# A change to a kernel

A Trainium2 kernel in raw Bass. Each change is traced through the code before it is run; then its result is given, and at the end why.

## The kernel

This version passes the check below. Parts that the changes do not touch are left out, as marked.

~~~python
import concourse.bass as bass
from concourse import mybir
from contextlib import ExitStack
def gnn_kernel(nc, x, src, dst, etype, ew, bases, w_comp, h_bias, W1, b1, out):
    f32, bf16, f16 = mybir.dt.float32, mybir.dt.bfloat16, mybir.dt.float16
    i32, u32, u16 = mybir.dt.int32, mybir.dt.uint32, mybir.dt.uint16
    ALU = mybir.AluOpType
    ACT = mybir.ActivationFunctionType
    AX = mybir.AxisListType
    P = 128
    N, D = x.shape
    E = src.shape[0]
    R, NB = w_comp.shape
    FT = D // P
    NT = -(-N // P)
    ROWS = [min(P, N - P * i) for i in range(NT)]
    GD = P // NB
    NG = -(-N // GD)
    TG = P // GD
    NGP = NT * TG
# ... lines 21 to 24 left out
    C0 = -(-T0 // P)
    T0P = T0 + UN
    CW = NT * GD
    EP, EC = 125, E // 125
    assert EP * EC == E
    PAD_DST = float(1 << 20)
    EPS = 1e-5
    PIECE = 256
    PIECES = NB * FT * D // PIECE
    assert PIECES % 2 == 0 and 1 + PIECES // 2 <= SURE
    LEAD = 3
    NPB = 4
    rec_d = nc.dram_tensor("edge_records", [E + P, 4], f32, kind="Internal").ap()
    tab0_d = nc.dram_tensor("rows_layer0", [N, D], f32, kind="Internal").ap()
    cum_d = nc.dram_tensor("running_counts", [T0 + 1, P, CW], u16, kind="Internal").ap()
    parts_d = nc.dram_tensor("bases_parts", [NB, P, 2 * FT * D], f16, kind="Internal").ap()
    wt_d = nc.dram_tensor("w1_transposed", [P, FT * D], f32, kind="Internal").ap()
    ctx = ExitStack()
    with ctx:
        def sb(name, shape, dt):
            return ctx.enter_context(nc.sbuf_tensor(name, shape, dt))
        def sem(name):
            return ctx.enter_context(nc.semaphore(name))
        Z = sb("Z", [P, NG, D], f32)
        gath = sb("gath", [P, UN, D], f32)
        base_ring = gath[:, :, :].rearrange("p k d -> p (k d)").bitcast(f16).rearrange(
            "p (r s f o) -> p r s f o", r=2, s=2, f=FT)
# ... lines 52 to 57 left out
        whole = chunk_data[:, 0:FT * D].rearrange("p (h n) -> p h n", h=2)
        raw = chunk_data[:, 0:(TG + 1) * CW].bitcast(u16).rearrange("p (r g c) -> p r g c", r=2, c=CW)
        w1t = chunk_data[:, FT * D:2 * FT * D].bitcast(f16).rearrange("p (s f o) -> p s f o", s=2, f=FT)
        gained = chunk_data[:, 2 * FT * D:2 * FT * D + NT * P // 2].bitcast(u16).rearrange("p (a d) -> p a d", a=NT)
        slots = sb("slots", [1, T0P], i32)
        ends = sb("ends", [1, NGP + 1], i32)
# ... lines 64 to 69 left out
        b1_t = snap[:, :, :, :].rearrange("p h k c -> p (h k c)").bitcast(f32)[:, 0:D]
        iota_b = sb("iota_b", [P, CW], bf16)
        ident = sb("ident", [P, P], f32)
        iota_f = sb("iota_f", [P, P], f32)
        ones = sb("ones", [P, P], f32)
        part_f = sb("part_f", [P, 1], f32)
# ... lines 76 to 78 left out
        mv = sb("mv", [P, NT, 2], f32)
        rstd = sb("rstd", [P, NT], f32)
        nmr = sb("nmr", [P, NT], f32)
        eps_t = sb("eps_t", [P, 1], f32)
# ... lines 83 to 91 left out
        SC_BASE, SC_W, SC_U, NSC = NGP, NGP + 1, NGP + 2, NGP + 3
# ... lines 93 to 96 left out
        scale, unscale = scale_i[:, :].bitcast(f32), unscale_i[:, :].bitcast(f32)
        m_g = sb("m_g", [P, TG], f32)
        unscale_g = bound[:, 0:NGP]
        unscale_n = sb("unscale_n", [P, NT], f32)
# ... lines 101 to 113 stand in the diff
            late_at[0] += words(dt, n)
            assert late_at[0] <= NG * D
            return flat[:, a:late_at[0]].bitcast(dt)
        x_sb = early(f32, NT * D).rearrange("p (t d) -> p t d", t=NT)
        w_sb = early(f32, FT * D).rearrange("p (c i) -> p c i", c=FT)
        wt_sb = early(f32, FT * D).rearrange("p (f o) -> p f o", f=FT)
        iota_i = early(i32, CW)
        e_src, e_dst, e_typ, e_nxt = (early(i32, EC)[0:EP, :] for _ in range(4))
        e_wt = early(f32, EC)[0:EP, :]
        rec = early(f32, EC * 4)[0:EP, :].rearrange("p (c k) -> p c k", k=4)
        past = early(f32, 4)
        viol = early(f32, EC)[0:EP, :]
        viol_s = early(f32, 1)[0:EP, :]
        t_i = early(i32, EC)[0:EP, :]
        ga, gb = (early(bf16, EC)[0:EP, :] for _ in range(2))
        flat_ga, flat_gb = (early(bf16, n * EC)[0:EP, :] for n in (NT, TG))
        oh_ga, oh_gb = (a.rearrange("p (a c) -> p a c", c=EC) for a in (flat_ga, flat_gb))
        pm_i = early(i32, 4)
        pm_f = early(f32, 4)
        squares = early(f32, FT * D)
        b_row = early(f32, D)[0:1, :]
        m_j, m_a = (early(f32, n) for n in (TG, NT))
# ... lines 136 to 144 stand in the diff
        so_rec = early(f32, 4)[0:EP, :]
        so_dst = early(i32, 1)[0:EP, :]
        so_grp = early(f32, 1)[0:EP, :]
        so_oh = early(f32, NGP)[0:EP, :]
        so_prod = early(f32, NGP)[0:EP, :]
        so_posf = early(f32, 1)[0:EP, :]
# ... lines 151 to 160 stand in the diff
        MID_AT = -(-late_at[0] // D) * D
        late_at[0] = MID_AT
        offs = late(u32, C0)
        gsc = late(f32, C0)
        padr = late(f32, C0 * P * 4).rearrange("p (c e k) -> p c e k", c=C0, k=4)
        blk_i = late(i32, 1)
        part_of = late(u32, T0P)
        tile_of = late(f32, T0P)
        outside = late(f32, T0P)
        blk = late(f32, 1)
        wc = late(f32, NB)
        wbm = late(f32, 4)
        wblk = late(f32, 4 * NB).rearrange("p (t b) -> p t b", t=4)
        PS = ctx.enter_context(nc.psum_tensor("PS", [P, 8, D], f32))
        iota_ps = PS[:, 7, 0:GD]
# ... lines 176 to 178 left out
        s_xin = sem("s_xin")
        s_win = sem("s_win")
# ... lines 181 to 185 left out
        s_ident = sem("s_ident")
# ... lines 187 to 189 left out
        s_cnt = sem("s_cnt")
        s_flag = sem("s_flag")
        s_deg = sem("s_deg")
        s_deg_sqrt = sem("s_deg_sqrt")
# ... lines 194 to 199 stand in the diff
        s_sq0 = sem("s_sq0")
        s_sq_zero = sem("s_sq_zero")
        s_piece = sem("s_piece")
        s_brow = sem("s_brow")
# ... lines 204 to 217 left out
        s_tb = sem("s_tb")
        s_oht = sem("s_oht")
        s_types = sem("s_types")
        s_look = sem("s_look")
        s_adx = sem("s_adx")
        s_val = sem("s_val")
        s_wparts = sem("s_wparts")
        s_stat0 = sem("s_stat0")
        s_sd0 = sem("s_sd0")
        s_nmr0 = sem("s_nmr0")
        s_h0 = sem("s_h0")
        s_tab0 = sem("s_tab0")
        s_wtr = sem("s_wtr")
        s_wev = sem("s_wev")
        s_wt_out = sem("s_wt_out")
        s_zero_src = sem("s_zero_src")
        s_zero_dma = sem("s_zero_dma")
# ... lines 235 to 284 left out
        s_out = sem("s_out")
        PASSES = [list(range(i, min(i + 4, NT))) for i in range(0, NT, 4)]
        GROUPS = [list(range(TG * i, min(TG * (i + 1), NG))) for i in range(NT)]
# ... lines 288 to 296 stand in the diff
        def counts_of(j, s=0):
            home = Z[:, TG * (j // 2) + SLOT_H:TG * (j // 2) + TG, :].rearrange("p s d -> p (s d)").bitcast(f16)
            at = NT * P * (2 * (j % 2) + s)
            return home[:, at:at + NT * P].rearrange("p (a d) -> p a d", a=NT)
        def parts(i, k, s):
            return nslot(i, k).bitcast(f16)[:, D * s:D * (s + 1)]
        def zparts(g, s):
            return Z[:, g, :].bitcast(f16)[:, D * s:D * (s + 1)]
# ... lines 305 to 324 left out
        def kept(p, c):
            tiles, ops = PASSES[p], []
            if all(r == P for r in (ROWS[i] for i in tiles)):
                there = Z[:, TG * tiles[0]:TG * (tiles[-1] + 1), :].rearrange("p (t s) d -> p t (s d)", s=TG)
                at = D * SLOT_XT + P * c
                return [(there[:, :, at:at + P], PS[:, c, 0:P * len(tiles)].rearrange("p (t n) -> p t n", n=P))]
            for k, i in enumerate(tiles):
                ops.append((nslot(i, SLOT_XT)[:, P * c:P * c + ROWS[i]], PS[:, c, P * k:P * k + ROWS[i]]))
# ... lines 333 to 338 left out
        def _(sp):
# ... lines 340 to 342 left out
            sp.dma_start(e_nxt[EP - 1:EP, 0:EC - 1], dst[1 + (EP - 1) * EC:E].rearrange("(p c) -> p c", p=1)).then_inc(s_edges, 16)
# ... lines 344 to 346 left out
            full = N // P
            sp.dma_start(x_sb[:, 0:full, :], x[0:full * P, :].rearrange("(t p) d -> p t d", p=P)).then_inc(s_xin, 16)
            sp.dma_start(x_sb[0:ROWS[-1], full, :], x[full * P:N, :]).then_inc(s_xin, 16)
            for t in range(4):
                sp.dma_start(wc[R * t:R * (t + 1), :], w_comp[:, :]).then_inc(s_wc, 16)
            sp.dma_start(w_sb, W1.rearrange("(c p) i -> p c i", p=P)).then_inc(s_win, 16)
            sp.dma_start(b_row, b1.rearrange("(p d) -> p d", p=1)).then_inc(s_brow, 16)
            sp.wait_ge(s_rec, 5)
# ... lines 355 to 366 stand in the diff
            sp.wait_ge(s_zero_src, 1)
            sp.dma_start(cum_d[0, :, :], snap[:, 0, 0, :]).then_inc(s_zero_dma, 16)
            def zero(a, b):
# ... lines 370 to 380 stand in the diff
                    if n is not None:
                        if h or not isinstance(n, int):
                            sp.wait_ge(s_sq, n + h)
# ... lines 384 to 409 left out
            def load_whole(n):
                for h in range(2):
# ... lines 412 to 414 left out
                    if n < NB:
                        sp.dma_start(there.rearrange("p (f o) -> p f o", o=D),
                                     bases[n, P * FT // 2 * h:P * FT // 2 * (h + 1), :].rearrange("(f p) o -> p f o", p=P)
                                     ).then_inc(s_whole[h], 16)
                    else:
                        sp.dma_start(there, wt_d[:, FT * D // 2 * h:FT * D // 2 * (h + 1)]).then_inc(s_whole[h], 16)
# ... lines 421 to 425 left out
            sp.dma_start(hb_t, h_bias.rearrange("(p d) -> p d", p=1).to_broadcast([P, D])).then_inc(s_bias, 16)
            sp.dma_start(b1_t, b1.rearrange("(p d) -> p d", p=1).to_broadcast([P, D])).then_inc(s_bias, 16)
# ... lines 428 to 442 left out
            for p, tiles in enumerate(PASSES):
                for b in range(NB if p else 0):
                    sp.wait_ge(s_base_used, n - 1)
                    if b == 1:
                        for i in PASSES[p - 1]:
                            sp.dma_start(nslot(i, SLOT_X)[0:ROWS[i], :], x[P * i:P * i + ROWS[i], :]).then_inc(s_xre[i], 16)
# ... lines 449 to 460 left out
            for i in PASSES[-1]:
                sp.dma_start(nslot(i, SLOT_X)[0:ROWS[i], :], x[P * i:P * i + ROWS[i], :]).then_inc(s_xre[i], 16)
            for i in range(NT):
                sp.wait_ge(s_res, i + 1)
                sp.dma_start(out[P * i:P * i + ROWS[i], :], nslot(i, SLOT_X1)[0:ROWS[i], :]).then_inc(s_out, 16)
            sp.wait_ge(s_out, 16 * NT)
        @block.gpsimd
        def _(pool):
# ... lines 469 to 473 left out
            pool.wait_ge(s_ident, 1)
            nc.gpsimd.tensor_copy(expand, ident[:, :].unsqueeze(2).to_broadcast([P, P, R])).then_inc(s_expand, 1)
# ... lines 476 to 486 left out
            pool.wait_ge(s_offs, 1)
            for c in range(C0):
                pool.indirect_dma_start(
                    out=padr[:, c, :, :].rearrange("p e k -> p (e k)"), out_offset=None, in_=rec_d[:, :],
# ... lines 491 to 498 stand in the diff
                h = k // HALF
                if k % HALF == 0:
                    pool.wait_ge(s_staged, h + 1 if i is None else i * 2 + (h + 1))
                if i is not None:
                    pool.wait_ge(s_mm, (i - 1) * UN + (k + 1))
                    pool.nop(nofuse=True)
                pool.indirect_dma_start(
# ... lines 506 to 511 stand in the diff
                for k in range(UN):
                    gather(k, i)
            bodies = bodies_of(pool)
# ... lines 515 to 519 left out
            for i in range(NT):
                xs = nslot(i, SLOT_X)[0:ROWS[i], :]
                pool.wait_ge(s_xre[i], 16)
                nc.gpsimd.tensor_tensor(xs, xs, hb_t[0:ROWS[i], :], ALU.add).then_inc(s_xb, 1)
        @block.scalar
        def _(act):
# ... lines 526 to 531 stand in the diff
            act.wait_ge(s_win, 16)
            for k, a, r in ((SQ_EW, e_wt, EP), (SQ_WC, wc, P), (SQ_W, w_sb.rearrange("p c i -> p (c i)"), P), (SQ_B, b_row, 1)):
# ... lines 534 to 566 stand in the diff
                for k in range(UN):
                    h = k // HALF
                    if k or i is not None:
                        act.wait_ge(s_counted, t0 + k)
# ... lines 571 to 574 left out
                    nc.scalar.copy(snap[:, h, k % HALF, :], PS[:, 6, 0:CW]).then_inc(s_snap, 1)
                    if k % HALF == 1:
                        for q in range(HALF * h, HALF * h + HALF):
                            act.wait_ge(s_gathered[q], before + 16)
                        nc.scalar.copy(stage[:, h, :], src0[:, bass.ds(t0 + (UN + HALF * h), HALF)]).then_inc(s_staged, 1)
# ... lines 580 to 594 left out
            def back(g):
                act.wait_ge(s_zt, g + 1)
                nc.scalar.activation(zparts(g, 0), PS[:, zbank(g), :], ACT.Copy, scale=scale[:, g:g + 1]).then_inc(s_zhi, 1)
            def split(n):
                for h in range(2):
                    act.wait_ge(s_whole[h], 16 * (n + 1))
                    if n < NB:
# ... lines 602 to 604 left out
                        there, col = base_ring[:, n % 2, 0, FT // 2 * h:FT // 2 * (h + 1), :], SC_BASE
                    else:
                        there, col = w1t[:, 0, FT // 2 * h:FT // 2 * (h + 1), :], SC_W
                    nc.scalar.activation(there.rearrange("p f o -> p (f o)"), whole[:, h, :], ACT.Copy,
                                         scale=scale[:, col:col + 1]).then_inc(s_whi, 1)
            def keep(p):
                act.wait_ge(s_base_used, NB * (p + 1))
                for c in range(1, FT, 2):
                    for there, here in kept(p, c):
                        last = nc.scalar.activation(there, here, ACT.Copy, scale=unscale[:, SC_BASE:SC_BASE + 1])
                    last.then_inc(s_accfree[1], 1)
            def turned_h(i):
                r = ROWS[i]
                act.wait_ge(s_htr, i + 1)
                nc.scalar.copy(parts(i, SLOT_HT, 0).rearrange("p (f n) -> p f n", f=FT)[:, :, 0:r],
                               PS[:, 6, :].rearrange("p (f n) -> p f n", f=FT)[:, :, 0:r]).then_inc(s_hhi, 1)
            def scaled_u(i):
                r = ROWS[i]
                act.wait_ge(s_ub, i + 1)
                nc.scalar.activation(parts(i, SLOT_U, 0)[0:r, :], nslot(i, SLOT_H)[0:r, :], ACT.Copy,
                                     scale=dis_up[0:r, i:i + 1]).then_inc(s_uhi, 1)
            def normalise(i):
                r = ROWS[i]
                act.wait_ge(s_stat1, i + 1)
                nc.scalar.activation(rstd[0:r, i:i + 1], mv[0:r, i, 1:2], ACT.Sqrt, bias=eps_t[0:r, :]).then_inc(s_sd1, 1)
                act.wait_ge(s_nmr1, i + 1)
                nc.scalar.activation(nslot(i, SLOT_H)[0:r, :], nslot(i, SLOT_X1)[0:r, :], ACT.Relu,
                                     bias=nmr[0:r, i:i + 1], scale=rstd[0:r, i:i + 1]).then_inc(s_h1, 1)
# ... lines 633 to 639 left out
            nc.scalar.activation(dis[:, :], dis[:, :], ACT.Sqrt).then_inc(s_deg_sqrt, 1)
# ... lines 641 to 661 left out
            for i in range(NT):
                r = ROWS[i]
# ... lines 664 to 666 left out
                nc.scalar.activation(gath[0:r, i % UN, :], PS[0:r, FBANK[i], :], ACT.Relu,
                                     scale=dis[0:r, i:i + 1]).then_inc(s_relu, 1)
        @block.vector
        def _(dve):
            v = nc.vector
            chain = [0]
            def link(ins):
                ins.then_inc(s_link, 1)
                chain[0] += 1
                dve.wait_ge(s_link, chain[0])
            v.memset(e_nxt, 1 << 20).then_inc(s_fill, 1)
            v.memset(ones[:, :], 1.0)
            v.memset(eps_t[:, :], EPS)
            v.memset(snap[:, :, :, :], 0).then_inc(s_zero_src, 1)
            v.memset(mv[:, :, :], 0.0)
# ... lines 682 to 686 left out
            link(v.tensor_copy(part_f[:, :], part_i[:, :]))
            v.tensor_scalar(ident[:, :], iota_f[:, :], part_f[:, :], None, ALU.is_equal).then_inc(s_ident, 1)
            v.tensor_copy(iota_ps, iota_f[:, 0:GD])
# ... lines 690 to 692 left out
            v.tensor_scalar(m_j, iota_f[:, 0:TG], pm_f[:, 0:1], None, ALU.is_equal)
            link(v.tensor_scalar(m_a, iota_f[:, 0:NT], pm_f[:, 1:2], None, ALU.is_equal))
            link(v.tensor_scalar(pm_i[:, 2:3], part_i[:, :], 4, None, ALU.logical_shift_right))
            link(v.tensor_copy(pm_f[:, 2:3], pm_i[:, 2:3]))
            v.tensor_scalar(m_g[:, :], iota_f[:, 0:TG], pm_f[:, 2:3], None, ALU.is_equal)
# ... lines 698 to 702 left out
            for a in range(NT):
                v.tensor_scalar(oh_ga[:, a, :], ga, float(a), None, ALU.is_equal).then_inc(s_ohg, 1)
            for b in range(TG):
                v.tensor_scalar(oh_gb[:, b, :], gb, float(b), None, ALU.is_equal).then_inc(s_ohg, 1)
            link(v.tensor_tensor(viol, e_dst, e_nxt, ALU.is_gt))
            link(v.reduce_sum(viol_s, viol, AX.X))
            K = NT * TG
            dve.wait_ge(s_cnt_part, 1)
            link(v.tensor_tensor(tmp_g[0:K], PS[0:K, 0, 0:TG * TG].rearrange("p (b j) -> p b j", j=TG),
                                 m_j[0:K, :].unsqueeze(1).to_broadcast([K, TG, TG]), ALU.mult))
            link(v.reduce_sum(prt_g[0:K, :], tmp_g[0:K], AX.X))
            v.tensor_tensor(exp_g[0:K, :].rearrange("p (a b) -> p a b", a=NT),
                            prt_g[0:K, :].unsqueeze(1).to_broadcast([K, NT, TG]),
                            m_a[0:K, :].unsqueeze(2).to_broadcast([K, NT, TG]), ALU.mult).then_inc(s_exp, 1)
            dve.wait_ge(s_cnt, 1)
            v.tensor_scalar(flag[0:1, :], PS[0:1, 1, NGP:NGP + 1], 1.0, None, ALU.min).then_inc(s_flag, 1)
            link(v.tensor_copy(cnt, PS[:, 1, 0:NGP]))
            v.tensor_tensor(bound[:, 0:NGP], cnt, cnt, ALU.mult)
            def chunks(cnt_, nch_, nch_i_, kend_, dD_, n):
                link(v.tensor_scalar(nch_i_, cnt_, float(P - 1), None, ALU.add))
                link(v.tensor_scalar(nch_i_, nch_i_, 7, None, ALU.logical_shift_right))
                link(v.tensor_copy(nch_, nch_i_))
                v.scalar_tensor_tensor(dD_, nch_, -float(P), cnt_, ALU.mult, ALU.add)
                link(v.tensor_tensor_scan(kend_, ones[:, 0:n], nch_, 0.0, ALU.mult, ALU.add))
            chunks(cnt, nch, nch_i, kend, dD, NGP)
            link(v.tensor_tensor_scan(cum, ones[:, 0:NGP], cnt, 0.0, ALU.mult, ALU.add))
            link(v.tensor_scalar(bodies_t[0:1, :], kend[0:1, NG - 1:NG], float(UN - 1), None, ALU.add))
            v.tensor_scalar(bodies_t[0:1, :], bodies_t[0:1, :], UN.bit_length() - 1, None,
                            ALU.logical_shift_right).then_inc(s_bodies, 1)
# ... lines 732 to 748 stand in the diff
                v.tensor_scalar(tri, iota_f[:, :], part_f[:, :], None, ALU.is_gt)
                dve.wait_ge(s_rec, 5)
                with dve.Fori(0, EC) as j:
                    dve.wait_ge(s_so_out, j * 16)
# ... lines 753 to 760 left out
                    v.tensor_scalar(so_oh, iota_f[0:EP, 0:NGP], so_grp, None, ALU.is_equal).then_inc(s_so_oh, 1)
                    dve.wait_ge(s_so_mm, j + 1)
                    v.tensor_tensor(so_prod, PS[0:EP, 2, 0:NGP], so_oh, ALU.mult).then_inc(s_so_v, 1)
                    v.tensor_tensor(so_next[0:1, :], PS[0:1, 3, 0:NGP], so_next[0:1, :], ALU.add).then_inc(s_so_v, 1)
                    dve.wait_ge(s_so_v, j * 7 + 6)
# ... lines 766 to 777 stand in the diff
            link(v.scalar_tensor_tensor(rel, blk, -float(R), part_f[:, :], ALU.mult, ALU.add))
            link(v.tensor_scalar(wbm, iota_f[:, 0:4], blk, None, ALU.is_equal))
            link(v.tensor_tensor(wblk, wc.unsqueeze(1).to_broadcast([P, 4, NB]),
                                 wbm.unsqueeze(2).to_broadcast([P, 4, NB]), ALU.mult))
            for s in range(3):
                part = wparts[:, s, :].rearrange("p (t b) -> p t b", b=NB)
                if s < 2:
                    link(v.tensor_copy(part, wblk))
# ... lines 786 to 796 stand in the diff
            for c in range(C0):
                v.tensor_copy(typ16[:, c, :], padr[:, c, :, 2]).then_inc(s_ploc, 1)
            for c in range(C0):
# ... lines 800 to 803 left out
                v.tensor_copy(wtT[:, P * c:P * c + P], PS[:, bank, 2 * P:3 * P])
                v.tensor_copy(src0[:, P * c:P * c + n], PS[:, bank, P:P + n]).then_inc(s_pev, 1)
            dve.wait_ge(s_pev, C0)
            link(v.tensor_scalar(part_of, src0, P - 1, None, ALU.bitwise_and))
            link(v.tensor_scalar(negr, part_of, -1.0, None, ALU.mult))
            link(v.tensor_scalar(part_of, src0, 7, None, ALU.logical_shift_right))
            link(v.tensor_copy(tile_of, part_of))
            link(v.tensor_scalar(outside, dloc0, GD - 0.5, 1024.0, ALU.is_gt, ALU.mult))
            link(v.scalar_tensor_tensor(adx, tile_of, float(GD), dloc0, ALU.mult, ALU.add))
            v.tensor_tensor(adx, adx, outside, ALU.add).then_inc(s_adx, 1)
            dve.wait_ge(s_adx, 1)
            def value(q):
                dve.wait_ge(s_look, q + 1)
                v.tensor_tensor(val_v[:, 16 * q:16 * q + 16, :],
                                PS[:, 4 + q % 2, 0:16 * NB].rearrange("p (t b) -> p t b", b=NB),
# ... lines 819 to 828 stand in the diff
            def col(tab, t):
                return tab[:, t:t + 1] if isinstance(t, int) else tab[:, bass.ds(t, 1)]
            def select(k, t):
                v.tensor_scalar(oh_ad[:, k % 4, :], iota_b[:, :], col(adx, t), None, ALU.is_equal)
                vals = val[:, t * NB:t * NB + NB] if isinstance(t, int) else val[:, bass.ds(t * NB, NB)]
                v.scalar_tensor_tensor(
                    sel[:, k % 4, :].rearrange("p (b d) -> p b d", b=NB), iota_ps.unsqueeze(1).to_broadcast([P, NB, GD]),
                    col(dloc0, t), vals.unsqueeze(2).to_broadcast([P, NB, GD]), ALU.is_equal, ALU.mult
# ... lines 837 to 842 stand in the diff
                v.tensor_scalar(sq_diag[0:NSQ, :], ident[0:NSQ, 0:NSQ], sq_max[0:NSQ, :], None, ALU.mult).then_inc(s_sqd[n], 1)
                dve.wait_ge(s_sqall[n], 1)
                link(v.tensor_copy(sq_all[:, :], PS[:, 5, 0:NSQ]))
            def powers(a, b):
# ... lines 847 to 849 left out
                link(v.tensor_scalar(he, he, 3.0, None, ALU.add))
                link(v.tensor_scalar(he, he, 1, None, ALU.logical_shift_right))
                v.tensor_scalar(sc, he, -1.0, 127.0 + 79.0, ALU.mult, ALU.add)
                link(v.tensor_scalar(us, he, 127.0 - 79.0, None, ALU.add))
                v.tensor_scalar(sc, sc, 23, None, ALU.logical_shift_left)
                link(v.tensor_scalar(us, us, 23, None, ALU.logical_shift_left))
            HH = 1.001 * D
            largest(0)
            link(v.tensor_scalar(sq_max[:, :], sq_all[:, SQ_EW:SQ_EW + 1], sq_all[:, SQ_WC:SQ_WC + 1], HH, ALU.mult, ALU.mult))
            link(v.tensor_scalar(bound[:, 0:NGP], bound[:, 0:NGP], sq_max[:, :], None, ALU.mult))
            powers(0, NGP)
            link(v.tensor_tensor(unscale_g[:, :].rearrange("p (i j) -> p i j", j=TG),
# ... lines 862 to 868 stand in the diff
                for k in range(UN):
                    if k or i is not None:
                        dve.wait_ge(s_counted, t0 + k)
                    select(k + LEAD, t0 + (k + LEAD))
                    if k == 0:
                        row = nc.values_load_multi_w_load_instructions(
                            slots[0:1, bass.ds(t0, UN)], engines=bass.OrderedEngineSet([dve.engine]),
                            min_val=0, max_val=NG - 1,
                            skip_runtime_bounds_check_because="the table's values are clamped to the last slot")[1]
# ... lines 878 to 881 left out
                    v.tensor_tensor(z, z, PS[:, k % NPB, :], ALU.add).then_inc(s_added, 1)
# ... lines 883 to 889 left out
            def matrices():
                v.tensor_reduce(sq[:, SQ_BASE:SQ_BASE + 1], sq_piece[:, :], AX.X, ALU.max).then_inc(s_base_sq, 1)
# ... lines 892 to 894 left out
                link(v.scalar_tensor_tensor(bound[:, SC_U:SC_U + 1], sq_all[:, SQ_W:SQ_W + 1], HH, sq_all[:, SQ_B:SQ_B + 1],
                                            ALU.mult, ALU.add))
                link(v.tensor_scalar(bound[:, SC_U:SC_U + 1], bound[:, SC_U:SC_U + 1], 2.0, None, ALU.mult))
                powers(NGP, NSC)
                v.memset(sq_max[:, :], 0.0).then_inc(s_scale[1], 1)
            def back(g):
                dve.wait_ge(s_zhi, g + 1)
                v.scalar_tensor_tensor(zparts(g, 1), PS[:, zbank(g), :], scale[:, g:g + 1], zparts(g, 0),
                                       ALU.mult, ALU.subtract).then_inc(s_zlo, 1)
            def split(n):
                ring, col = (base_ring[:, n % 2], SC_BASE) if n < NB else (w1t, SC_W)
                for h in range(2):
                    dve.wait_ge(s_whi, 2 * n + h + 1)
                    hi, lo = (ring[:, s, FT // 2 * h:FT // 2 * (h + 1), :].rearrange("p f o -> p (f o)") for s in range(2))
                    v.scalar_tensor_tensor(lo, whole[:, h, :], scale[:, col:col + 1], hi, ALU.mult, ALU.subtract
                                           ).then_inc(s_wlo, 1)
            def keep(p):
                dve.wait_ge(s_base_used, NB * (p + 1))
                for c in range(0, FT, 2):
                    for there, here in kept(p, c):
                        last = v.tensor_scalar(there, here, unscale[:, SC_BASE:SC_BASE + 1], None, ALU.mult)
                    last.then_inc(s_accfree[0], 1)
            def moments(i):
                r = ROWS[i]
# ... lines 919 to 921 left out
                v.scalar_tensor_tensor(x1, PS[0:r, 6, :], unscale_n[0:r, i:i + 1], nslot(i, SLOT_X)[0:r, :],
                                       ALU.mult, ALU.add).then_inc(s_x1, 1)
# ... lines 924 to 926 left out
                v.bn_aggr(mv[0:r, i, :], stats[0:r, :]).then_inc(s_stat1, 1)
                dve.wait_ge(s_sd1, i + 1)
                v.reciprocal(rstd[0:r, i:i + 1], rstd[0:r, i:i + 1]).then_inc(s_rcp1, 1)
                dve.wait_ge(s_rcp1, i + 1)
                v.scalar_tensor_tensor(nmr[0:r, i:i + 1], mv[0:r, i, 0:1], -1.0, rstd[0:r, i:i + 1],
                                       ALU.mult, ALU.mult).then_inc(s_nmr1, 1)
            def turned_h(i):
                r = ROWS[i]
                hi, lo = (parts(i, SLOT_HT, s).rearrange("p (f n) -> p f n", f=FT)[:, :, 0:r] for s in range(2))
                dve.wait_ge(s_hhi, i + 1)
                v.tensor_tensor(lo, PS[:, 6, :].rearrange("p (f n) -> p f n", f=FT)[:, :, 0:r], hi,
                                ALU.subtract).then_inc(s_hlo, 1)
            def add_b(i):
                r = ROWS[i]
                dve.wait_ge(s_u, i + 1)
                v.scalar_tensor_tensor(nslot(i, SLOT_H)[0:r, :], PS[0:r, 7, :], unscale[0:r, SC_W:SC_W + 1], b1_t[0:r, :],
                                       ALU.mult, ALU.add).then_inc(s_ub, 1)
            def scale_u(i):
                r = ROWS[i]
                dve.wait_ge(s_uhi, i + 1)
                v.scalar_tensor_tensor(parts(i, SLOT_U, 1)[0:r, :], nslot(i, SLOT_H)[0:r, :], dis_up[0:r, i:i + 1],
                                       parts(i, SLOT_U, 0)[0:r, :], ALU.mult, ALU.subtract).then_inc(s_uev, 1)
            def counts(j):
                n = len(GROUPS[j])
                dve.wait_ge(s_raw[j % 2], raw_done(j))
                def gain(there):
                    return v.tensor_tensor(there[:, :, 0:GD * n].rearrange("p a (g d) -> p g a d", g=n),
                                           raw[:, j % 2, 1:n + 1, :].rearrange("p g (a d) -> p g a d", a=NT),
                                           raw[:, j % 2, 0:n, :].rearrange("p g (a d) -> p g a d", a=NT),
                                           ALU.subtract)
                def own(s):
                    there = counts_of(j, s)[:, j, 0:GD * n]
                    v.tensor_tensor(there, there, ident[:, 0:GD * n], ALU.add).then_inc(s_counts, 1)
                gain(counts_of(j)).then_inc(s_split, 1)
                with dve.If(big > 0):
# ... lines 962 to 964 left out
                    v.tensor_tensor(counts_of(j, 1)[:, :, 0:GD * n], gained[:, :, 0:GD * n], counts_of(j)[:, :, 0:GD * n],
                                    ALU.subtract).then_inc(s_rest, 1)
# ... lines 967 to 978 left out
            link(v.tensor_reduce(sq_max[:, :], PS[:, 6, 0:CW], AX.X, ALU.max))
            link(v.reduce_sum(dis[:, :], PS[:, 6, 0:CW].rearrange("p (a d) -> p a d", a=NT), AX.X))
            v.tensor_scalar(dis[:, :], dis[:, :], 1.0, None, ALU.add).then_inc(s_deg, 1)
            dve.wait_ge(s_deg_sqrt, 1)
            link(v.reciprocal(dis[:, :], dis[:, :]))
            link(v.tensor_scalar(dis_up[:, :], dis[:, :], scale[:, SC_U:SC_U + 1], None, ALU.mult))
            v.tensor_scalar(dis[:, :], dis[:, :], unscale[:, SC_U:SC_U + 1], None, ALU.mult).then_inc(s_dis, 1)
            dve.wait_ge(s_big_t, 1)
            link(v.tensor_reduce(sq_diag[0:1, 0:1], PS[0:1, 7, 0:P], AX.X, ALU.max))
# ... lines 988 to 1015 left out
            for i in range(NT):
                r = ROWS[i]
                x1 = nslot(i, SLOT_X1)[0:r, :]
                dve.wait_ge(s_relu, i + 1)
                v.tensor_tensor(x1, gath[0:r, i % UN, :], x1, ALU.add).then_inc(s_res, 1)
        @block.tensor
        def _(pe):
            mm, tr = nc.tensor.matmul, nc.tensor.transpose
            pe.wait_ge(s_ohg, NT + TG)
            K = NT * TG
            for j in range(EC // TG):
                st = EC // TG
                last = mm(PS[0:K, 0, 0:TG * TG], flat_ga[:, j::st], flat_gb[:, j::st], start=(j == 0), stop=(j == st - 1))
            last.then_inc(s_cnt_part, 1)
# ... lines 1030 to 1035 stand in the diff
                with pe.Fori(0, EC) as j:
                    pe.wait_ge(s_so_oh, j + 1)
# ... lines 1038 to 1055 stand in the diff
                if c >= 2:
                    pe.wait_ge(s_pev, c - 1)
                for at, field in enumerate((1, 0, 3)):
                    last = tr(PS[:, 2 + c % 2, P * at:P * (at + 1)], padr[:, c, :, field], ident[:, :])
                last.then_inc(s_ptr, 1)
            pe.wait_ge(s_pev, C0)
# ... lines 1062 to 1072 stand in the diff
                pe.wait_ge(s_oht, q + 1)
                if q >= 2:
                    pe.wait_ge(s_val, q - 1)
                for j in range(4):
                    for s in range(3):
                        last = mm(PS[:, 4 + q % 2, 4 * NB * j:4 * NB * (j + 1)], oh_t[:, q % 2, P * j:P * (j + 1)],
# ... lines 1079 to 1087 stand in the diff
                    pe.wait_ge(s_gathered[k], 16)
                    pe.wait_ge(s_selected, k + 1)
                    if k >= NPB:
                        pe.wait_ge(s_added, k - NPB + 1)
# ... lines 1092 to 1095 left out
                mm(PS[:, k % NPB, :], sel[:, k % 4, :], gath[:, k, :], start=True, stop=True).then_inc(s_mm, 1)
# ... lines 1097 to 1104 left out
                mm(PS[:, 6, 0:CW], oh_r[:, k % 4, :], oh_ad[:, k % 4, :], start=first, stop=True,
                   skip_group_check=not first).then_inc(s_counted, 1)
            pe.wait_ge(s_val, VG)
            def largest(n):
                tr(PS[0:NSQ, 4, 0:P], sq[:, :], ident[:, :]).then_inc(s_sqt[n], 1)
                pe.wait_ge(s_sqd[n], 1)
                mm(PS[:, 5, 0:NSQ], ones[0:NSQ, :], sq_diag[0:NSQ, :], start=True, stop=True).then_inc(s_sqall[n], 1)
# ... lines 1112 to 1123 left out
            def turn(g):
                if zbank_before(g):
                    pe.wait_ge(s_zlo, zbank_before(g))
                for f in range(FT):
                    last = tr(PS[:, zbank(g), P * f:P * (f + 1)], Z[:, g, P * f:P * (f + 1)], ident[:, :])
                last.then_inc(s_zt, 1)
            def turn_x(i):
                r = ROWS[i]
# ... lines 1132 to 1136 left out
                for f in range(FT):
                    last = tr(PS[0:r, 6, P * f:P * (f + 1)], nslot(i, SLOT_XT)[:, P * f:P * f + r], ident[:, :])
                last.then_inc(s_xtr, 1)
            def turn_h(i):
                r = ROWS[i]
                pe.wait_ge(s_h1, i + 1)
                for f in range(FT):
                    last = tr(PS[:, 6, P * f:P * f + r], nslot(i, SLOT_H)[0:r, P * f:P * (f + 1)], ident[0:r, 0:r])
                last.then_inc(s_htr, 1)
            def project(i):
                r = ROWS[i]
# ... lines 1148 to 1152 left out
                for f in range(FT):
                    for s, q in ((0, 0), (0, 1), (1, 0)):
                        last = mm(PS[0:r, 7, :], parts(i, SLOT_HT, s)[:, P * f:P * f + r], w1t[:, q, f, :],
                                  start=(f == s == q == 0), stop=(f == FT - 1 and s == 1))
                last.then_inc(s_u, 1)
# ... lines 1158 to 1164 left out
            tr(PS[0:1, 7, 0:P], sq_max[:, :], ident[:, :]).then_inc(s_big_t, 1)
# ... lines 1166 to 1168 left out
            for p, tiles in enumerate(PASSES):
# ... lines 1170 to 1172 left out
                for b in range(NB):
# ... lines 1174 to 1177 left out
                    for c in range(FT):
                        if p and b == 0:
                            pe.wait_ge(s_accfree[c % 2], 2 * (p - 1) + c // 2 + 1)
                        for f in range(FT):
                            at = P * f + GD * b
                            for s, q in ((0, 0), (0, 1), (1, 0)):
                                zs = Z[:, gs[0]:gs[-1] + 1, :].rearrange("p g d -> p (g d)").bitcast(f16).rearrange(
                                    "p (g n) -> p g n", n=2 * D)[:, :, D * q + at:D * q + at + GD]
                                last = mm(PS[:, c, 0:nodes], base_ring[:, n % 2, s, f, P * c:P * (c + 1)], zs,
# ... lines 1187 to 1189 left out
                    last.then_inc(s_base_used, 1)
# ... lines 1191 to 1251 left out
~~~

## The check

Each version is built for the chip and then run in the instruction-level simulator with its race detector on. The run must end, and the outputs must be finite and agree with the reference within bounds. A version can fail by a data race, a semaphore race, a deadlock, NaN or inf, wrong values, a read of memory that it has not written, or a refusal by the build. The simulator fills memory that was never written with NaN and refuses most reads of bytes that still belong to an earlier tile.

## Change 1, to the kernel above

~~~diff
--- before.py
+++ after.py
@@ -101,13 +101,14 @@
         dis_up = sb("dis_up", [P, NT], f32)
         bodies_t = sb("bodies_t", [1, 1], i32)
         flat = Z[:, :, :].rearrange("p g d -> p (g d)")
-        early_at, late_at = [0], [64 * D]
+        LATE_AT = 60 * D
+        early_at, late_at = [0], [LATE_AT]
         def words(dt, n):
             return n if dt in (f32, i32, u32) else -(-n // 2)
         def early(dt, n):
             a = early_at[0]
             early_at[0] += words(dt, n)
-            assert early_at[0] <= 64 * D
+            assert early_at[0] <= LATE_AT
             return flat[:, a:early_at[0]].bitcast(dt)
         def late(dt, n):
             a = late_at[0]
@@ -136,9 +137,10 @@
         tmp_g = early(f32, TG * TG).rearrange("p (b j) -> p b j", b=TG)
         prt_g = early(f32, TG)
         exp_g = early(f32, NGP)
-        cnt, cum, nch, kend, dD, le, junk = (early(f32, NGP) for _ in range(7))
+        cnt, cum, nch, kend, dD = (early(f32, NGP) for _ in range(5))
+        le, junk = (early(f32, C0 * NGP).rearrange("p (c g) -> p c g", c=C0) for _ in range(2))
         nch_i = early(i32, NGP)
-        tt = early(f32, 1)
+        tt = early(f32, C0)
         gt = early(f32, C0)
         oacc = early(f32, C0)
         tri = early(f32, P)
@@ -151,10 +153,12 @@
         so_pos = early(u32, 1)[0:EP, :]
         so_next = early(f32, NGP)
         EARLY_END = early_at[0]
-        wtT = late(f32, C0 * P)
         typ16 = late(bf16, C0 * P).rearrange("p (c e) -> p c e", c=C0)
         expand = late(bf16, P * R).rearrange("p (t r) -> p t r", r=R)
-        types_b = late(bf16, 2 * 4 * P).rearrange("p (s c) -> p s c", s=2)
+        LOOK_AT = -(-late_at[0] // D) * D
+        late_at[0] = LOOK_AT
+        wtT = late(f32, C0 * P)
+        types_b = late(bf16, 3 * 4 * P).rearrange("p (s c) -> p s c", s=3)
         oh_t = late(bf16, 2 * 4 * P).rearrange("p (s c) -> p s c", s=2)
         rel = late(f32, 1)
         wparts = late(bf16, 3 * 4 * NB).rearrange("p (s n) -> p s n", s=3)
@@ -194,6 +198,7 @@
         s_dis = sem("s_dis")
         s_bodies = sem("s_bodies")
         s_offs = sem("s_offs")
+        s_table = sem("s_table")
         s_slot_ps = sem("s_slot_ps")
         s_slots = sem("s_slots")
         s_sq = sem("s_sq")
@@ -288,9 +293,10 @@
         VG = T0P // 16
         assert VG * 16 == T0P
         HALF = UN // 2
-        LATE_AT = 64 * D
+        XEARLY = 6
+        LN_AT = NT - XEARLY + 1
         ZPOOL = -(-EARLY_END // D) * D
-        ZDMA = ZPOOL // D * 5 // 8 * D
+        ZDMA = (NT + 2 * FT) * D
         SLOT_X1, SLOT_U, SLOT_H, SLOT_HT, SLOT_X, SLOT_XT = range(6)
         def nslot(i, k):
             return Z[:, TG * i + k, :]
@@ -355,12 +361,8 @@
             sp.dma_start(rec_d[0:E, :].rearrange("(p c) k -> p (c k)", p=EP),
                          rec.rearrange("p c k -> p (c k)")).then_inc(s_rec_out, 16)
             sp.dma_start(rec_d[E:E + P, :], past).then_inc(s_rec_out, 16)
-            sp.wait_ge(s_h0, NT)
-            sp.dma_start(tab0_d[0:full * P, :].rearrange("(t p) d -> p t d", p=P), x_sb[:, 0:full, :]).then_inc(s_tab0, 16)
-            sp.dma_start(tab0_d[full * P:N, :], x_sb[0:ROWS[-1], full, :]).then_inc(s_tab0, 16)
             sp.wait_ge(s_wev, FT)
             sp.dma_start(wt_d[:, :], wt_sb.rearrange("p f o -> p (f o)")).then_inc(s_wt_out, 16)
-            sp.wait_ge(s_tab0, 32)
             sp.wait_ge(s_wt_out, 16)
             sp.wait_ge(s_slots, 1)
             sp.wait_ge(s_sq0, 4)
@@ -370,11 +372,16 @@
                 sp.dma_start(flat[:, a:b].rearrange("p (n d) -> p n d", d=D),
                              snap[:, :, :, :].rearrange("p h k c -> p (h k c)").bitcast(f32)[:, 0:D].unsqueeze(1)
                              .to_broadcast([P, (b - a) // D, D])).then_inc(s_zero_dma, 16)
-            zero(0, ZDMA)
+            zero(NT * D, ZDMA)
             sp.wait_ge(s_adx, 1)
             zero(MID_AT, NG * D)
-            sp.wait_ge(s_val, VG)
-            zero(LATE_AT, MID_AT)
+            sp.wait_ge(s_h0, NT)
+            sp.dma_start(tab0_d[0:full * P, :].rearrange("(t p) d -> p t d", p=P), x_sb[:, 0:full, :]).then_inc(s_tab0, 16)
+            sp.dma_start(tab0_d[full * P:N, :], x_sb[0:ROWS[-1], full, :]).then_inc(s_tab0, 16)
+            sp.wait_ge(s_tab0, 32)
+            zero(0, NT * D)
+            sp.wait_ge(s_tb, VG)
+            zero(LATE_AT, LOOK_AT)
             pieces_d = bases.rearrange("b i o -> (b i o)").rearrange("(n p o) -> n p o", p=P, o=PIECE)
             def send_snaps(i, n=None):
                 for h in range(2):
@@ -491,8 +498,7 @@
                     in_offset=bass.IndirectOffsetOnAxis(ap=offs[:, c:c + 1], axis=0)).then_inc(s_padr, 16)
             nc.gpsimd.memset(flat[:, ZPOOL:LATE_AT], 0.0)
             pool.wait_ge(s_slots, 1)
-            pool.wait_ge(s_tab0, 32)
-            pool.wait_ge(s_wt_out, 16)
+            pool.wait_ge(s_stat0, 1)
             pool.wait_ge(s_sq0, 4)
             nc.gpsimd.memset(flat[:, ZDMA:ZPOOL], 0.0).then_inc(s_zero_pool, 1)
             def gather(k, i=None):
@@ -506,6 +512,7 @@
                     out=gath[:, k, :], out_offset=None, in_=tab0_d[:, :],
                     in_offset=bass.IndirectOffsetOnAxis(ap=stage[:, h, k % HALF:k % HALF + 1], axis=0),
                 ).then_inc(s_gathered[k], 16)
+            pool.wait_ge(s_tab0, 32)
             for k in range(UN):
                 gather(k)
             with pool.Fori(1, SURE) as i:
@@ -526,6 +533,9 @@
             act.wait_ge(s_edges, 96)
             for k, a in enumerate((e_src, e_dst, e_typ, e_wt)):
                 nc.scalar.copy(rec[:, :, k], a).then_inc(s_rec, 1)
+            for f in range(FT):
+                act.wait_ge(s_wtr, f + 1)
+                nc.scalar.copy(wt_sb[:, f, :], PS[:, 5 + f % 2, :]).then_inc(s_wev, 1)
             act.wait_ge(s_sq_zero, 1)
             act.wait_ge(s_brow, 16)
             act.wait_ge(s_wc, 64)
@@ -534,33 +544,33 @@
                 if k:
                     act.wait_ge(s_sq0, k)
                 nc.scalar.activation(squares[0:r, 0:a.shape[1]], a, ACT.Square, accum_out=sq[0:r, k:k + 1]).then_inc(s_sq0, 1)
-            act.wait_ge(s_stat0, 1)
-            nc.scalar.activation(rstd[:, :], mv[:, :, 1], ACT.Sqrt, bias=eps_t[:, :]).then_inc(s_sd0, 1)
-            act.wait_ge(s_nmr0, 1)
-            for i in range(NT):
-                r = ROWS[i]
-                nc.scalar.activation(x_sb[0:r, i, :], x_sb[0:r, i, :], ACT.Relu, bias=nmr[0:r, i:i + 1],
-                                     scale=rstd[0:r, i:i + 1]).then_inc(s_h0, 1)
-            for f in range(FT):
-                act.wait_ge(s_wtr, f + 1)
-                nc.scalar.copy(wt_sb[:, f, :], PS[:, 6, :]).then_inc(s_wev, 1)
-            for q in range(VG):
-                act.wait_ge(s_tb, q + 1)
-                if q >= 2:
-                    act.wait_ge(s_oht, q - 1)
-                nc.scalar.copy(types_b[:, q % 2, :], PS[:, 2 + q % 2, :]).then_inc(s_types, 1)
             def rows(t, k):
                 bias = negr[:, t:t + 1] if isinstance(t, int) else negr[:, bass.ds(t, 1)]
                 nc.scalar.activation(dist_r[:, k % 2, :], iota_f[:, :], ACT.Abs, bias=bias, scale=1.0).then_inc(s_dist, 1)
                 act.wait_ge(s_dist, t + 1)
                 nc.scalar.activation(oh_r[:, k % 4, :], dist_r[:, k % 2, :], ACT.Relu, bias=1.0, scale=-1.0).then_inc(s_rows, 1)
+            def table_rows():
+                act.wait_ge(s_stat0, 1)
+                nc.scalar.activation(rstd[:, :], mv[:, :, 1], ACT.Sqrt, bias=eps_t[:, :]).then_inc(s_sd0, 1)
+                act.wait_ge(s_nmr0, 1)
+                for i in range(NT):
+                    r = ROWS[i]
+                    nc.scalar.activation(x_sb[0:r, i, :], x_sb[0:r, i, :], ACT.Relu, bias=nmr[0:r, i:i + 1],
+                                         scale=rstd[0:r, i:i + 1]).then_inc(s_h0, 1)
             act.wait_ge(s_pev, C0)
             for h in range(2):
                 nc.scalar.copy(stage[:, h, :], src0[:, HALF * h:HALF * h + HALF]).then_inc(s_staged, 1)
             act.wait_ge(s_adx, 1)
             for t in range(LEAD):
                 rows(t, t)
-            act.wait_ge(s_zero_dma, 16 * 4)
+            for q in range(VG):
+                if q == LN_AT:
+                    table_rows()
+                act.wait_ge(s_tb, q + 1)
+                if q >= 3:
+                    act.wait_ge(s_oht, q - 2)
+                nc.scalar.copy(types_b[:, q % 3, :], PS[:, q % 4, :]).then_inc(s_types, 1)
+            act.wait_ge(s_zero_dma, 16 * 5)
             def copies(i=None, n=None):
                 t0 = 0 if i is None else i * UN
                 before = 0 if i is None else i * 16
@@ -732,17 +742,18 @@
             v.memset(ends[0:1, 0:1], 0)
             v.tensor_copy(ends[0:1, 1:NGP + 1], kend[0:1, :])
             for c in range(C0):
-                col = slice(c, c + 1)
-                link(v.tensor_scalar(tt, part_f[:, :], float(P * c), None, ALU.add))
-                link(v.tensor_scalar(le, kend, tt, None, ALU.is_le))
-                v.reduce_sum(gt[:, col], le, AX.X)
-                link(v.tensor_tensor(junk, le, dD, ALU.mult))
-                link(v.reduce_sum(oacc[:, col], junk, AX.X))
-                link(v.scalar_tensor_tensor(oacc[:, col], tt, float(P), oacc[:, col], ALU.mult, ALU.add))
-                v.tensor_scalar(offs[:, col], oacc[:, col], float(E), None, ALU.min)
-                link(v.tensor_scalar(gt[:, col], gt[:, col], float(NG - 1), None, ALU.min))
-                link(v.tensor_scalar(gsc[:, col], gt[:, col], float(GD), None, ALU.mult))
-            v.tensor_tensor(so_next[0:1, :], cum[0:1, :], cnt[0:1, :], ALU.subtract).then_inc(s_offs, 1)
+                last = v.tensor_scalar(tt[:, c:c + 1], part_f[:, :], float(P * c), None, ALU.add)
+            link(last)
+            link(v.tensor_tensor(le, kend.unsqueeze(1).to_broadcast([P, C0, NGP]),
+                                 tt.unsqueeze(2).to_broadcast([P, C0, NGP]), ALU.is_le))
+            v.reduce_sum(gt, le, AX.X)
+            link(v.tensor_tensor(junk, le, dD.unsqueeze(1).to_broadcast([P, C0, NGP]), ALU.mult))
+            link(v.reduce_sum(oacc, junk, AX.X))
+            link(v.scalar_tensor_tensor(oacc, tt, float(P), oacc, ALU.mult, ALU.add))
+            v.tensor_scalar(offs, oacc, float(E), None, ALU.min).then_inc(s_offs, 1)
+            link(v.tensor_scalar(gt, gt, float(NG - 1), None, ALU.min))
+            v.tensor_scalar(gsc, gt, float(GD), None, ALU.mult)
+            v.tensor_tensor(so_next[0:1, :], cum[0:1, :], cnt[0:1, :], ALU.subtract).then_inc(s_table, 1)
             dve.wait_ge(s_flag, 1)
             unsorted = dve.value_load(flag[0:1, 0:1], min_val=0, max_val=1)
             with dve.If(unsorted > 0):
@@ -766,12 +777,12 @@
                     v.reduce_sum(so_posf, so_prod, AX.X).then_inc(s_so_v, 1)
                     dve.wait_ge(s_so_v, j * 7 + 7)
                     v.tensor_copy(so_pos, so_posf).then_inc(s_so_pos, 1)
-            dve.wait_ge(s_xin, 32)
-            for i in range(NT):
+            def moments0(i):
                 r = ROWS[i]
                 link(v.bn_stats(stats[0:r, :], x_sb[0:r, i, :]))
                 link(v.bn_aggr(mv[0:r, i, :], stats[0:r, :]))
-            v.memset(tt, 0.0).then_inc(s_stat0, 1)
+                if i == NT - 1:
+                    v.memset(tt, 0.0).then_inc(s_stat0, 1)
             dve.wait_ge(s_wc, 64)
             link(v.tensor_scalar(blk_i, part_i[:, :], 5, None, ALU.logical_shift_right))
             link(v.tensor_copy(blk, blk_i))
@@ -786,11 +797,11 @@
                     link(v.tensor_tensor(wblk, wblk, part, ALU.subtract))
                 else:
                     v.tensor_copy(part, wblk).then_inc(s_wparts, 1)
-            dve.wait_ge(s_sd0, 1)
-            link(v.reciprocal(rstd[:, :], rstd[:, :]))
-            v.scalar_tensor_tensor(nmr[:, :], mv[:, :, 0], -1.0, rstd[:, :], ALU.mult, ALU.mult).then_inc(s_nmr0, 1)
             dve.wait_ge(s_slot_ps, 1)
             v.tensor_copy(slots[0:1, :], PS[0:1, 2, 0:T0P]).then_inc(s_slots, 1)
+            dve.wait_ge(s_xin, 32)
+            for i in range(XEARLY):
+                moments0(i)
             dve.wait_ge(s_padr, 16 * C0)
             for c in range(C0):
                 v.tensor_scalar(padr[:, c, :, 1], padr[:, c, :, 1], gsc[:, c:c + 1], None, ALU.subtract).then_inc(s_ploc, 1)
@@ -819,10 +830,16 @@
                                 wtT[:, 16 * q:16 * q + 16].unsqueeze(2).to_broadcast([P, 16, NB]),
                                 ALU.mult).then_inc(s_val, 1)
             for q in range(VG):
+                if q == LN_AT:
+                    dve.wait_ge(s_sd0, 1)
+                    link(v.reciprocal(rstd[:, :], rstd[:, :]))
+                    v.scalar_tensor_tensor(nmr[:, :], mv[:, :, 0], -1.0, rstd[:, :], ALU.mult, ALU.mult).then_inc(s_nmr0, 1)
                 dve.wait_ge(s_types, q + 1)
                 if q >= 2:
                     dve.wait_ge(s_look, q - 1)
-                v.tensor_scalar(oh_t[:, q % 2, :], types_b[:, q % 2, :], rel, None, ALU.is_equal).then_inc(s_oht, 1)
+                v.tensor_scalar(oh_t[:, q % 2, :], types_b[:, q % 3, :], rel, None, ALU.is_equal).then_inc(s_oht, 1)
+                if q + XEARLY < NT:
+                    moments0(q + XEARLY)
                 if q >= 1:
                     value(q - 1)
             value(VG - 1)
@@ -837,6 +854,8 @@
                     ).then_inc(s_selected, 1)
             for t in range(LEAD):
                 select(t, t)
+            dve.wait_ge(s_val, VG)
+            v.memset(flat[:, LOOK_AT:MID_AT], 0.0)
             def largest(n):
                 dve.wait_ge(s_sqt[n], 1)
                 link(v.tensor_reduce(sq_max[0:NSQ, :], PS[0:NSQ, 4, 0:P], AX.X, ALU.max))
@@ -862,7 +881,7 @@
                                  unscale[:, 0:NGP].rearrange("p (i j) -> p i j", j=TG),
                                  m_g[:, :].unsqueeze(1).to_broadcast([P, NT, TG]), ALU.mult))
             v.reduce_sum(unscale_n[:, :], unscale_g[:, :].rearrange("p (i j) -> p i j", j=TG), AX.X).then_inc(s_scale[0], 1)
-            dve.wait_ge(s_zero_dma, 16 * 4)
+            dve.wait_ge(s_zero_dma, 16 * 5)
             dve.wait_ge(s_zero_pool, 1)
             def sums(i=None):
                 t0 = 0 if i is None else i * UN
@@ -1030,6 +1049,14 @@
             pe.wait_ge(s_exp, 1)
             mm(PS[:, 1, 0:NGP], ones[0:K, :], exp_g[0:K, :], start=True, stop=True)
             mm(PS[:, 1, NGP:NGP + 1], ones[0:EP, :], viol_s, start=True, stop=True).then_inc(s_cnt, 1)
+            pe.wait_ge(s_win, 16)
+            pe.wait_ge(s_ident, 1)
+            for f in range(FT):
+                if f >= 2:
+                    pe.wait_ge(s_wev, f - 1)
+                for c in range(FT):
+                    last = tr(PS[:, 5 + f % 2, P * c:P * (c + 1)], w_sb[:, c, P * f:P * (f + 1)], ident[:, :])
+                last.then_inc(s_wtr, 1)
             pe.wait_ge(s_flag, 1)
             unsorted = pe.value_load(flag[0:1, 0:1], min_val=0, max_val=1)
             with pe.If(unsorted > 0):
@@ -1038,18 +1065,10 @@
                     mm(PS[0:EP, 2, 0:NGP], tri[0:EP, 0:EP], so_oh, start=True, stop=False)
                     mm(PS[0:EP, 2, 0:NGP], ones[0:1, 0:EP], so_next[0:1, :], start=False, stop=True)
                     mm(PS[0:1, 3, 0:NGP], ones[0:EP, 0:1], so_oh, start=True, stop=True).then_inc(s_so_mm, 1)
-            pe.wait_ge(s_offs, 1)
+            pe.wait_ge(s_table, 1)
             for c in range(C0):
                 last = mm(PS[0:1, 2, P * c:P * (c + 1)], gt[:, c:c + 1], ident[:, :], start=True, stop=True)
             last.then_inc(s_slot_ps, 1)
-            pe.wait_ge(s_win, 16)
-            pe.wait_ge(s_ident, 1)
-            for f in range(FT):
-                if f:
-                    pe.wait_ge(s_wev, f)
-                for c in range(FT):
-                    last = tr(PS[:, 6, P * c:P * (c + 1)], w_sb[:, c, P * f:P * (f + 1)], ident[:, :])
-                last.then_inc(s_wtr, 1)
             pe.wait_ge(s_slots, 1)
             pe.wait_ge(s_ploc, 2 * C0)
             for c in range(C0):
@@ -1062,11 +1081,11 @@
             pe.wait_ge(s_expand, 1)
             pe.wait_ge(s_wparts, 1)
             def types(q):
-                if q >= 2:
-                    pe.wait_ge(s_types, q - 1)
+                if q >= 4:
+                    pe.wait_ge(s_types, q - 3)
                 for j in range(4):
                     t = (16 * q + 4 * j) % P
-                    last = mm(PS[:, 2 + q % 2, P * j:P * (j + 1)], expand[:, t:t + 4, :], typ16[:, 16 * q // P, :],
+                    last = mm(PS[:, q % 4, P * j:P * (j + 1)], expand[:, t:t + 4, :], typ16[:, 16 * q // P, :],
                               start=True, stop=True)
                 last.then_inc(s_tb, 1)
             def lookup(q):
@@ -1079,9 +1098,10 @@
                                   wparts[:, s, :], start=(s == 0), stop=(s == 2))
                 last.then_inc(s_look, 1)
             types(0)
+            types(1)
             for q in range(VG):
-                if q + 1 < VG:
-                    types(q + 1)
+                if q + 2 < VG:
+                    types(q + 2)
                 lookup(q)
             def chunk(k, i=None):
                 if i is None:
~~~

### Trace

1. Hunks in order.
 - `LATE_AT` becomes 60*D, as the early limit and the late start.
 - `le`, `junk`, `tt` gain a C0 axis.
 - The late layout becomes typ16, expand | LOOK_AT | wtT, types_b (3 slots), oh_t, rel, wparts | MID_AT.
 - `s_table` is new.
 - `XEARLY`, `LN_AT` are new, and `ZDMA` = (NT+2*FT)*D.
 - SP: the tab0 store moves later and the zero DMAs are recut.
 - Pool: waits `s_stat0` before its second memset; the `s_tab0` wait moves to the gathers.
 - ACT: the wt copies come earlier, from banks 5 and 6; layer norm moves into the lookup loop; types are read from banks q%4.
 - DVE: the chunk table is vectorised, the moments are split, and there is a memset of LOOK_AT:MID_AT.
 - PE: the W1 transposes move earlier, and types run two ahead over four banks.

2. Does the zeroing still cover Z? The pieces are [0, NT*D) DMA, [NT*D, ZDMA) DMA, [ZDMA, ZPOOL) Pool, [ZPOOL, LATE_AT) Pool, [LATE_AT, LOOK_AT) DMA, [LOOK_AT, MID_AT) DVE and [MID_AT, NG*D) DMA. No gap remains. x_sb, w_sb and wt_sb are the first three early allocations (NT*D, FT*D, FT*D), so ZDMA falls exactly at the end of wt_sb.

3. DMA count on `s_zero_dma`: the cum_d store, `zero(NT*D, ZDMA)`, `zero(MID_AT, NG*D)`, `zero(0, NT*D)` and `zero(LATE_AT, LOOK_AT)` make five. Both consumers wait `16 * 5`, the full total, so no partial count is mistaken for completion. ACT overwrites the source, snap, only after that wait.

4. Is each zeroed region dead?
 - w_sb, wt_sb: SP has waited `s_wev` FT (the transposes reading w_sb finished), `s_wt_out` 16, and `s_sq0` 4 (the square of W).
 - x_sb: SP waits `s_h0` NT, stores, then `s_tab0` 32 before `zero(0, NT*D)`. The DVE moments precede h0 through `s_stat0` and `s_nmr0`.
 - typ16, expand: the printed readers are the types matmuls, and `s_tb` VG counts their completion.
 - padr, offs, wc and the rest: after `s_adx` and `s_sq0` 4, as before.

5. The Pool memset of [ZDMA, ZPOOL) lost its `s_tab0` and `s_wt_out` waits; those concerned x_sb and wt_sb, both outside the range. What remains inside? `tt` is last written by `v.memset(tt, 0.0).then_inc(s_stat0, 1)`, now in `moments0(NT-1)`, and Pool waits for it. `gt` is read by PE before `s_slot_ps`, hence before `s_slots`. `squares` and `b_row` are covered by `s_sq0` 4. `rec` is read by the outgoing DMA; stat0 comes after DVE's wait on `s_padr`, whose gathers read rec_d. The rec_out wait itself lies in left-out lines.

6. DVE memset of LOOK_AT:MID_AT follows `dve.wait_ge(s_val, VG)`. The last value needs `s_look` VG (PE finished oh_t, wparts), PE needed `s_oht` VG, and DVE needed `s_types` VG (ACT's writes to types_b finished). wtT is read only by `value`. Could a later `z` accumulate meet the unlinked memset? The Trainium skill warns that same-engine read-after-write needs a semaphore; `largest(0)` supplies links on later DVE instructions, whose in-order completion covers the memset.

7. Types ring. PE writes bank q%4: types(4) reuses bank 0 after `s_types >= 1`, the copy of q=0; types(5) needs 2. types_b: ACT at q=3 writes slot 0 after `s_oht >= 1`. oh_t keeps two slots: q=2 waits `s_look >= 1`. All match the ring depths. Banks 0 and 1 were read earlier by DVE for cnt and flag; PE passes `s_pev` C0, later on DVE's queue, before types(0). Banks 2 and 3 were emptied by the same `s_pev`. Chunk matmuls use banks 0 to 3 after `pe.wait_ge(s_val, VG)`, which implies every types copy.

8. W1 transposes: f=0 bank 5, f=1 bank 6, f=2 bank 5 after `s_wev >= 1`, f=3 bank 6 after 2. PE never waits for wev 3 or 4 directly. Can lookup(1), in bank 5, collide with ACT's copy of f=2? lookup(1) waits `s_oht` 2, which waits `s_types` 2, issued by ACT after all wev copies on a strict FIFO queue. That orders it; bank 6 is first reused later still, in the counts.

9. Could the new queue orders deadlock? ACT now waits `s_wtr` before the squares. PE reaches those transposes after `s_exp`, which DVE gives from edge data without needing the squares. The unsorted branch wants `s_rec` 5, and ACT's copies for it precede the wt copies. ACT waits `s_adx` before the types loop, and DVE gives adx before its own loop.

10. Layer norm inside the loop. From the six slots per tile, UN=8 (base_ring fills gath) and K <= 128, NT may be taken near 10 for a sample run: LN_AT is then 5. moments0(6..9) run at DVE q=0..3, so stat0 comes at q=3, needing `s_types` 4. ACT has copied q=0..4 before `table_rows()`, giving 5. DVE finishes q=4, then at q=5 waits `s_sd0`, which ACT gives after stat0; `s_nmr0` precedes DVE's wait for types 6. In general stat0 falls at q=NT-7, below LN_AT=NT-5. VG must exceed LN_AT: PIECES forces SURE to at least 33 bodies when NB=8, so T0P/16 is well above it.

11. Vectorised table: le [P,C0,NGP] compares kend broadcast on axis 1 with tt broadcast on axis 2, same sense as before. `reduce_sum(gt, le)` is unlinked, but the next linked product comes after it, before gt's clamp. `offs` now raises `s_offs` itself. The clamp of gt is linked before `s_table`, which PE awaits for its gt matmul. gsc is unlinked, but linked instructions such as the blk chain precede its read with padr. so_next still follows the linked cum; PE's sort loop gates on `s_so_oh`, later on DVE.

12. Gathers wait `pool.wait_ge(s_tab0, 32)` immediately before the first, so tab0_d is complete. SP waits on ACT's h0, but ACT's wait for SP's zeros comes after its loop, so there is no cycle. Space: lowering the start to 60*D and rounding to LOOK_AT costs a few D at most (typ16 and expand near 4.4 D with R=32), and MID_AT ends near or below its old place. The early total, roughly 40 D on the sample shapes, stays under 60 D.

13. Weighed: no race, cycle or stale read was found. The riskiest new access is Pool's memset over the early scratch, closed by `pool.wait_ge(s_stat0, 1)` with `s_slots` and `s_sq0`; next is bank 5's reuse, closed through `s_types` and `s_oht`. The forecast is a pass, with the left-out rec_out wait and exact shapes as the residual doubt.

Verdict before the run: it passes the check (chance of passing: 85 in 100).

### Result

The version passed the check.

## Why change 1 passed

A near version deadlocked:

~~~text
DeadlockException: Deadlock detected!
simulate(): machine quiescent with 15 timeline(s) still parked — deadlock:
  Core 0: ACT waits for DVE, DVE waits for ACT.
  The program has branches, so an instruction said to be still to come may never run.
  Core 0: ACT is stuck at I-1321 (Activation, kernel.py:558): s_nmr0 (Sem158) is 0 and must be >= 1. DVE I-2585 (TensorScal
~~~

From that version to this one:

~~~diff
--- before.py
+++ after.py
@@ -831,4 +831,8 @@
                                 ALU.mult).then_inc(s_val, 1)
             for q in range(VG):
+                if q == LN_AT:
+                    dve.wait_ge(s_sd0, 1)
+                    link(v.reciprocal(rstd[:, :], rstd[:, :]))
+                    v.scalar_tensor_tensor(nmr[:, :], mv[:, :, 0], -1.0, rstd[:, :], ALU.mult, ALU.mult).then_inc(s_nmr0, 1)
                 dve.wait_ge(s_types, q + 1)
                 if q >= 2:
@@ -837,8 +841,4 @@
                 if q + XEARLY < NT:
                     moments0(q + XEARLY)
-                if q == LN_AT:
-                    dve.wait_ge(s_sd0, 1)
-                    link(v.reciprocal(rstd[:, :], rstd[:, :]))
-                    v.scalar_tensor_tensor(nmr[:, :], mv[:, :, 0], -1.0, rstd[:, :], ALU.mult, ALU.mult).then_inc(s_nmr0, 1)
                 if q >= 1:
                     value(q - 1)
~~~

The easiest place to break is where layer norm was threaded into the lookup loop. At `q == LN_AT`, ACT calls `table_rows()` before that trip's copy into `types_b`, so `s_types` stands at LN_AT while ACT waits `act.wait_ge(s_nmr0, 1)`. DVE must therefore give `s_nmr0` without needing `s_types` at LN_AT + 1.

Here it does. Its block (`s_sd0` wait, `link(v.reciprocal(...))`, then `nmr`) stands ahead of `dve.wait_ge(s_types, q + 1)`. The preceding trip needed only `s_types` at LN_AT, which ACT had already given. The last moments run at trip NT - 7, two trips before LN_AT = NT - 5, so `s_stat0` comes in time.

The near version had the same block after that wait and after `moments0`. DVE then needs the copy that ACT issues only after `table_rows()`, and ACT needs `s_nmr0` from DVE: a two-engine cycle. The message says "ACT waits for DVE, DVE waits for ACT", with `s_nmr0` at 0. DVE's own wait is cut off in the print; likely it is the one on `s_types`. The rule comes from the code and the message: each engine runs its waits in program order, so a value must be produced before its producer waits on an output that the consumer issues only after its wait for that value.

On a chip. No chip run of this version is shown, and a pass in the simulator leaves that open.

The trace in hindsight. The forecast was right. Step 10 decided it: it ran LN_AT by hand, with five types copied before `table_rows()`, and noted that `s_nmr0` precedes DVE's wait for types 6. That is exactly the order the near version reversed. Step 13 ranked Pool's memset as the riskiest access, while the near run points to the layer-norm order. Steps 10 and 12 rest on guessed shapes (NT near 10, early total about 40 D), and step 5 leaves the rec_out wait to left-out lines. The pass settles that the build accepts the layout and that no race was reported. The near run's stop inside `table_rows()` shows that VG exceeds LN_AT.

To carry over. When a two-way exchange between engines is moved inside a pipelined loop, run the trip where it happens on both queues and check that each reply is issued before its engine waits for an output that the other issues only after that reply.
